# A change to a kernel

A Trainium2 kernel in Tile. Each change is traced through the code before it is run; then its result is given, and at the end why.

## The kernel

This version passes the check below. Parts that the changes do not touch are left out, as marked.

~~~python
import math
from collections import deque
from contextlib import ExitStack
import concourse.bass as bass
import concourse.tile as tile
from concourse import mybir
from concourse._compat import with_exitstack
F32 = mybir.dt.float32
BF = mybir.dt.bfloat16
I32 = mybir.dt.int32
U16 = mybir.dt.uint16
U32 = mybir.dt.uint32
AF = mybir.ActivationFunctionType
OP = mybir.AluOpType
AX = mybir.AxisListType
DVE = mybir.EngineType.DVE
PSUM = bass.MemoryType.PSUM
DRAM = bass.MemoryType.DRAM
P = 128
D = 256
HEADS = 4
HD = 32
NE = 8
EPS = 1e-5
SLOPE = 0.01
G = 4
RING = 16
W = D + 1
AHEAD = 8
MSGS = 32
STOP = object()
@with_exitstack
def gps_kernel(ctx: ExitStack, tc: tile.TileContext, x, src, dst, wlr, bl, wq, wk, wv,
               w_out, b_out, rw, w1, b1, w2, b2, out):
    nc = tc.nc
    N = x.shape[0]
    E = src.shape[0]
    NB = (N + P - 1) // P
    tail = N - (NB - 1) * P
    EP = max(p for p in range(1, P + 1) if E % p == 0)
    EC = E // EP
    NCH = max(c for c in range(1, 6) if EC % c == 0)
    CW = EC // NCH
    NS = (E + NB * (P - 1)) // P
    groups = [(b, min(G, NB - b)) for b in range(0, NB, G)]
    falling = [(max(NB - r - G, 0), min(G, NB - r)) for r in range(0, NB, G)]
    NG = len(groups)
    NC = (NS + P - 1) // P
    FAR = 1 << 21
    def ends_by(r):
        p = 1 - math.sqrt((NB - r) * P / (NB * P)) if r < NB else 1.0
        spread = math.sqrt(E * p * (1 - p)) / P
        return int(E * p / P + r / 2 + 4.5 * math.hypot(spread, math.sqrt(r / 12)) + 2)
    due = [min(ends_by(min(r + G, NB)), NS) for r in range(0, NB, G)]
    consts = ctx.enter_context(tc.tile_pool(name="consts", bufs=1))
    dram = ctx.enter_context(tc.tile_pool(name="dram", bufs=1, space=DRAM))
    edges = dram.tile([E + P, 2], I32, name="edges")
    y_tab = [dram.tile([NB * P, D], F32, name=f"y{i}") for i in range(3)]
    z_tab = [dram.tile([NB * P, D], F32, name=f"z{i}") for i in range(3)]
    q_tab = dram.tile([P, NB * P], F32, name="q_tab")
    def rows(t, b, n):
        return t[b * P:(b + n) * P, :].rearrange("(j p) d -> p j d", p=P)
    def load_x(t, b, n):
        if b + n < NB or tail == P:
            nc.sync.dma_start(t[:, :n, :], rows(x, b, n))
            return
        nc.vector.memset(t, 0.0)
        if n > 1:
            nc.sync.dma_start(t[:, :n - 1, :], rows(x, b, n - 1))
        nc.sync.dma_start(t[:tail, n - 1, :], x[N - tail:N, :])
    def spread(t):
        return bass.AP(tensor=t.tensor, offset=t.offset,
                       ap=[[0, P], [D, t.shape[0]], [1, D]])
    diff = consts.tile([P, P], I32, name="diff")
    nc.gpsimd.iota(diff, pattern=[[1, P]], base=0, channel_multiplier=-1)
    ident = consts.tile([P, P], F32, name="ident")
    nc.vector.tensor_scalar(ident, diff, 0.0, None, op0=OP.is_equal)
    cols = consts.tile([P, P], F32, name="cols")
    nc.gpsimd.iota(cols, pattern=[[1, P]], base=0, channel_multiplier=0,
                   allow_small_or_imprecise_dtypes=True)
    ones = consts.tile([P, P], F32, name="ones")
    nc.vector.memset(ones, 1.0)
    due_sb = consts.tile([1, NG], F32, name="due_sb")
    for g in range(NG):
        nc.gpsimd.memset(due_sb[:, g:g + 1], float(due[g]))
    eps = consts.tile([P, 1], F32, name="eps")
    nc.vector.memset(eps, EPS)
    bl_sb = consts.tile([P, 3, D], F32, name="bl_sb")
    bo_sb = consts.tile([P, 1, D], F32, name="bo_sb")
    cw_sb = consts.tile([P, D], F32, name="cw_sb")
    slot_stack = ctx.enter_context(ExitStack())
    slotp = slot_stack.enter_context(tc.tile_pool(name="slotp", bufs=1, side="right"))
    where = slotp.tile([1, NS], I32, name="where")
    other = slotp.tile([1, 1], I32, name="other")
    src_of = slotp.tile([P, NC * P], I32, name="src_of")
    dst_of = slotp.tile([P, NC * P], F32, name="dst_of")
    def layer_norm(pool, o, t, n):
        st = pool.tile([P, G, nc.vector.BN_STATS_DIM], F32, name="st")
        mv = pool.tile([P, G, nc.vector.BN_AGGR_DIM], F32, name="mv")
        for j in range(n):
            nc.vector.bn_stats(st[:, j, :], t[:, j, :])
            nc.vector.bn_aggr(mv[:, j, :], st[:, j, :])
        rs = pool.tile([P, G], F32, name="rs")
        nc.scalar.activation(rs[:, :n], mv[:, :n, 1], AF.Sqrt, bias=eps)
        nc.vector.reciprocal(rs[:, :n], rs[:, :n])
        for j in range(n):
            nc.vector.tensor_scalar(o[:, j, :], t[:, j, :], mv[:, j, 0:1], rs[:, j:j + 1],
                                    op0=OP.subtract, op1=OP.mult)
    def linear(psum, bufs, pool, layer, w, hT, b, n):
        for j in range(n):
            if j % 2 == 0:
                yz = pool.tile([P, 2, 2 * D], F32, name="yz")
            p = psum.tile([P, 2 * D], F32, name="p_mm", tag="p_mm", bufs=bufs)
            for k in range(2):
                nc.tensor.matmul(p, hT[:, k, j * P:(j + 1) * P], w[:, k, :],
                                 start=(k == 0), stop=(k == 1))
            nc.scalar.copy(yz[:, j % 2, :D], p[:, :D])
            nc.vector.tensor_add(yz[:, j % 2, D:], p[:, D:], bl_sb[:, layer, :])
            if j % 2 == 1 or j == n - 1:
                m = j % 2 + 1
                nc.sync.dma_start(rows(y_tab[layer], b + j + 1 - m, m), yz[:, :m, :D])
                nc.sync.dma_start(rows(z_tab[layer], b + j + 1 - m, m), yz[:, :m, D:])
            yield
    with ExitStack() as first:
        keep = first.enter_context(tc.tile_pool(name="keep", bufs=1))
        sort = first.enter_context(tc.tile_pool(name="sort", bufs=1))
        work = first.enter_context(tc.tile_pool(name="work", bufs=2))
        psum = first.enter_context(tc.tile_pool(name="psum1", bufs=1, space=PSUM))
        blk = sort.tile([EP, EC], BF, name="blk")
        val = sort.tile([EP, EC, 2], I32, name="val")
        def blocks_of(o, t, lo):
            nc.vector.tensor_scalar(lo, t, P - 1, None, op0=OP.bitwise_and)
            nc.vector.tensor_scalar(t, t, 7, None, op0=OP.logical_shift_right)
            nc.vector.tensor_scalar(o, t, float(NB), None, op0=OP.min)
            nc.vector.scalar_tensor_tensor(t, o, float(P), lo, op0=OP.mult, op1=OP.add)
        for c in range(NCH):
            s = slice(c * CW, (c + 1) * CW)
            dst_i = work.tile([EP, CW], I32, name="dst_i", tag="t0")
            nc.sync.dma_start(dst_i, dst.rearrange("(p c) -> p c", p=EP)[:, s])
            src_i = work.tile([EP, CW], I32, name="src_i", tag="t1")
            nc.scalar.dma_start(src_i, src.rearrange("(p c) -> p c", p=EP)[:, s])
            lo = work.tile([EP, CW], I32, name="lo", tag="t2", bufs=1)
# ... lines 143 to 145 left out
        fill = sort.tile([P, 2], I32, name="fill")
# ... lines 147 to 151 left out
        nxt_i = sort.tile([EP, 1], I32, name="nxt_i")
        nc.vector.memset(nxt_i, FAR)
        nc.sync.dma_start(nxt_i[:EP - 1], dst.rearrange("(p c) -> p c", p=EP)[1:, 0:1])
        nxt = sort.tile([EP, 1], BF, name="nxt")
        nxt_lo = sort.tile([EP, 1], I32, name="nxt_lo")
        blocks_of(nxt, nxt_i, nxt_lo)
        falls = sort.tile([EP, NCH + 1], F32, name="falls")
        for c in range(NCH):
            s = slice(c * CW, min((c + 1) * CW, EC - 1))
            less = work.tile([EP, CW], BF, name="less", tag="eq")
# ... lines 162 to 165 left out
        fall = sort.tile([EP, 1], F32, name="fall")
        nc.vector.tensor_reduce(fall, falls, AX.X, OP.max)
        p_fall = psum.tile([1, 1], F32, name="p_fall", tag="p_sm")
        nc.tensor.matmul(p_fall, fall, ones[:EP, 0:1], start=True, stop=True)
        fall_i = sort.tile([1, 1], I32, name="fall_i")
# ... lines 171 to 173 left out
        def place_all():
            n_of = sort.tile([EP, NCH, NB + 1], F32, name="n_of")
            for c in range(NCH):
                for b in range(NB + 1):
                    eq = work.tile([EP, CW], BF, name="eq0", tag="eq")
# ... lines 179 to 181 left out
            n_all = sort.tile([EP, NB + 1], F32, name="n_all")
# ... lines 183 to 186 left out
            upper = sort.tile([P, P], F32, name="upper")
            nc.vector.tensor_scalar(upper, diff, 0.0, None, op0=OP.is_gt)
            p_tot = psum.tile([P, NB + 1], F32, name="p_tot", tag="p_sm")
            nc.tensor.matmul(p_tot, ones[:EP, :], n_all, start=True, stop=True)
            ends = sort.tile([EP, NB + 1], F32, name="ends_e")
            nc.vector.tensor_tensor_scan(ends, ones[:EP, :NB + 1], p_tot[:EP], 0.0,
                                         op0=OP.mult, op1=OP.add)
            base = [sort.tile([EP, NB + 1], F32, name=f"base{c}") for c in range(NCH)]
            nc.vector.tensor_sub(base[0], ends, p_tot[:EP])
            nc.vector.tensor_scalar(base[0], base[0], -1.0, None, op0=OP.add)
            p_ear = psum.tile([P, NB + 1], F32, name="p_ear", tag="p_sm")
# ... lines 198 to 201 left out
            ones_w = sort.tile([EP, CW], U16, name="ones_w")
            nc.vector.memset(ones_w, 1)
            for c in range(NCH):
                s = slice(c * CW, (c + 1) * CW)
                pos = work.tile([EP, CW], F32, name="pos", tag="t0")
                nc.vector.memset(pos, 0.0)
                for b in range(NB + 1):
                    eq = work.tile([EP, CW], U16, name="eq", tag="eq")
                    nc.vector.tensor_scalar(eq, blk[:, s], float(b), None, op0=OP.is_equal)
                    run = work.tile([EP, CW], F32, name="run", tag="t1")
# ... lines 212 to 214 left out
                at = work.tile([EP, CW], I32, name="at", tag="t2", bufs=1)
# ... lines 216 to 228 left out
        NK = (E + P - 1) // P
        first_of = sort.tile([P, 1], F32, name="first_of")
        nc.gpsimd.iota(first_of, pattern=[[0, 1]], base=0, channel_multiplier=P,
                       allow_small_or_imprecise_dtypes=True)
        first_r = sort.tile([P, NB + 1], F32, name="first_r")
        nc.gpsimd.iota(first_r, pattern=[[P, NB + 1]], base=0, channel_multiplier=0,
                       allow_small_or_imprecise_dtypes=True)
        KC = (NK + P - 1) // P
        samp_i = sort.tile([P, KC], I32, name="samp_i")
# ... lines 238 to 243 left out
        samp = sort.tile([P, KC], F32, name="samp")
        nc.vector.tensor_copy(samp, samp_i)
        p_lt = psum.tile([P, 1], F32, name="p_lt", tag="p_sm")
        for c in range(KC):
            past = work.tile([P, NB + 1], F32, name="past_s", tag="past_c")
# ... lines 249 to 251 left out
        row0 = sort.tile([NB + 1, 1], F32, name="row0")
        nc.vector.tensor_scalar(row0, p_lt[:NB + 1], -1.0, 0.0, op0=OP.add, op1=OP.max)
        nc.vector.tensor_scalar(row0, row0, float(P), None, op0=OP.mult)
        row_i = sort.tile([NB + 1, 1], I32, name="row_i")
        nc.vector.tensor_copy(row_i, row0)
        near = sort.tile([NB + 1, P, 2], I32, name="near")
# ... lines 258 to 260 left out
        start_c = sort.tile([P, 1], F32, name="start_c")
        nc.vector.memset(start_c, 0.0)
        near_lt = sort.tile([NB + 1, P], F32, name="near_lt")
# ... lines 264 to 266 left out
        turn_i = sort.tile([P, NB + 1], I32, name="turn_i")
        nc.gpsimd.iota(turn_i, pattern=[[1, NB + 1]], base=-NB, channel_multiplier=1)
        turn = sort.tile([P, NB + 1], F32, name="turn")
        nc.vector.tensor_scalar(turn, turn_i, 0.0, None, op0=OP.is_equal)
        p_st = psum.tile([P, NB + 1], F32, name="p_st", tag="p_sm")
        nc.tensor.matmul(p_st, start_c.to_broadcast([P, P]), turn, start=True, stop=True)
        starts = sort.tile([P, NB + 1], F32, name="starts")
        nc.vector.tensor_copy(starts, p_st)
        n_i = sort.tile([P, NB], I32, name="n_i")
# ... lines 276 to 278 left out
        slots = sort.tile([P, NB], F32, name="slots")
        nc.vector.tensor_copy(slots, n_i)
        ends = sort.tile([P, NB], F32, name="ends")
        nc.vector.tensor_tensor_scan(ends, ones[:, :NB], slots, 0.0, op0=OP.mult, op1=OP.add)
        shift = sort.tile([P, NB], F32, name="shift")
# ... lines 284 to 286 left out
        step = sort.tile([P, NB], F32, name="step")
        nc.vector.memset(step[:, NB - 1:], float(FAR))
        nc.vector.tensor_sub(step[:, :NB - 1], shift[:, 1:], shift[:, :NB - 1])
        p_en = psum.tile([P, P], F32, name="p_en", tag="p_sm")
        nc.tensor.transpose(p_en[:NB, :], ends, ident)
        end_c = sort.tile([NB, 1], F32, name="end_c")
        nc.vector.tensor_copy(end_c, p_en[:NB, 0:1])
        for s0 in range(0, NS, 512):
            n = min(512, NS - s0)
            nums = work.tile([NB, 512], F32, name="nums", bufs=1)
            nc.gpsimd.iota(nums, pattern=[[1, 512]], base=s0, channel_multiplier=0,
                           allow_small_or_imprecise_dtypes=True)
            past = work.tile([NB, 512], F32, name="past", bufs=1)
            nc.vector.tensor_scalar(past, nums, end_c, None, op0=OP.is_ge)
            p_blk = psum.tile([1, 512], F32, name="p_blk", tag="p_sm")
# ... lines 302 to 304 left out
        late = sort.tile([1, 2 * NG], F32, name="late")
# ... lines 306 to 314 left out
        any_late = sort.tile([1, 1], F32, name="any_late")
        nc.vector.tensor_reduce(any_late, late, AX.X, OP.max)
        nc.vector.tensor_copy(other, any_late)
        slot_no = sort.tile([P, NC], F32, name="slot_no")
        nc.gpsimd.iota(slot_no, pattern=[[P, NC]], base=0, channel_multiplier=1,
                       allow_small_or_imprecise_dtypes=True)
        for c in range(NC):
            past = work.tile([P, NB], F32, name="past_c")
            nc.vector.tensor_scalar(past, ends, slot_no[:, c:c + 1], None, op0=OP.is_le)
            of = work.tile([P, 2], F32, name="of")
# ... lines 325 to 331 left out
            of_i = work.tile([P, 1], I32, name="of_i")
# ... lines 333 to 335 left out
            got = work.tile([P, P, 2], I32, name="got")
# ... lines 337 to 339 left out
            got_f = work.tile([P, 2, P], F32, name="got_f")
# ... lines 341 to 343 left out
            for t, to in ((0, src_of), (1, dst_of)):
                p_t = psum.tile([P, P], F32, name="p_t", tag="p_mm", bufs=5)
                nc.tensor.transpose(p_t, got_f[:, t, :], ident)
                nc.vector.tensor_copy(to[:, c * P:(c + 1) * P], p_t)
        wlr0 = keep.tile([P, 2, 2 * D], F32, name="wlr0")
        nc.scalar.dma_start(wlr0, wlr[:, 0])
        wq_sb = keep.tile([P, 2, HEADS * HD], F32, name="wq_sb")
        nc.scalar.dma_start(wq_sb, wq)
        wkv_sb = keep.tile([P, 2, 2, HEADS * HD], F32, name="wkv_sb")
        nc.scalar.dma_start(wkv_sb[:, :, 0, :], wk)
        nc.scalar.dma_start(wkv_sb[:, :, 1, :], wv)
        wo_sb = keep.tile([P, D], F32, name="wo_sb")
        nc.scalar.dma_start(wo_sb, w_out)
        key = keep.tile([P, NB, P], F32, name="key")
        value = keep.tile([P, NB, P + 1], F32, name="value")
        nc.vector.memset(value[:, :, P:], 1.0)
        tops = keep.tile([P, NG], F32, name="tops")
        for g, (b, n) in enumerate(groups):
            valid = min(N - b * P, n * P)
            xt = work.tile([P, G, D], F32, name="xt")
            load_x(xt, b, n)
            layer_norm(work, xt, xt, n)
            p_tr = psum.tile([P, 2, G * P], F32, name="p_tr", tag="p_tr")
# ... lines 367 to 370 left out
            xT = work.tile([P, 2, G * P], F32, name="xT")
            nc.scalar.copy(xT[:, :, :n * P], p_tr[:, :, :n * P])
            p_k = psum.tile([P, 2 * D], F32, name="p_k", tag="p_mm", bufs=5)
# ... lines 374 to 377 left out
            p_q = psum.tile([P, 2 * D], F32, name="p_q", tag="p_mm", bufs=5)
# ... lines 379 to 381 left out
            qT = work.tile([P, G * P], F32, name="qT")
            nc.scalar.activation(qT[:, :n * P], p_q[:, :n * P], AF.Copy, scale=HD ** -0.5)
            nc.scalar.dma_start(q_tab[:, b * P:(b + n) * P], qT[:, :n * P])
            for j in range(n):
                p_kv = psum.tile([P, 2, P], F32, name="p_kv", tag="p_mm", bufs=5)
# ... lines 387 to 393 left out
        top = keep.tile([P, 1], F32, name="top")
        nc.vector.reduce_max(top, tops, axis=AX.X)
        p_top = psum.tile([P, P], F32, name="p_top", tag="p_sm")
        nc.tensor.transpose(p_top, top.to_broadcast([P, P]), ident)
        top_r = keep.tile([P, 1, P], F32, name="top_r")
        nc.vector.tensor_copy(top_r[:, 0, :], p_top)
        p_ctx = psum.tile([P, P + 1], F32, name="p_ctx", tag="p_sm")
# ... lines 401 to 410 left out
        rsum = keep.tile([P, 1], F32, name="rsum")
        nc.vector.reciprocal(rsum, p_ctx[:, P:])
        ctx_bd = keep.tile([P, P], F32, name="ctx_bd")
# ... lines 414 to 417 left out
        p_ct = psum.tile([P, P], F32, name="p_ct", tag="p_sm")
        nc.tensor.transpose(p_ct, ctx_bd, ident)
        ctx_t = keep.tile([P, P], F32, name="ctx_t")
        nc.vector.tensor_copy(ctx_t, p_ct)
        p_cw = psum.tile([P, D], F32, name="p_cw", tag="p_sm")
        nc.tensor.matmul(p_cw, ctx_t, wo_sb, start=True, stop=True)
        nc.vector.tensor_copy(cw_sb, p_cw)
    def slot(layer, s, at, to_of, msgs, work, psum):
        w = W if layer == 0 else D
        msg = msgs[s % len(msgs)]
        nc.gpsimd.indirect_dma_start(
            out=msg[:, :D], out_offset=None, in_=y_tab[layer],
            in_offset=bass.IndirectOffsetOnAxis(ap=src_of[:, s:s + 1], axis=0))
        hot = work.tile([P, P], F32, name="hot", bufs=4)
        nc.vector.tensor_scalar(hot, cols, dst_of[:, s:s + 1], None, op0=OP.is_equal)
        p = psum.tile([P, W], F32, name="p_agg", bufs=2)
        nc.tensor.matmul(p[:, :w], hot, msg[:, :w], start=True, stop=True)
        to = to_of[:, bass.ds(at, w)]
        nc.vector.tensor_add(to, to, p[:, :w])
    def addresses(s, n, held):
        _, at = nc.values_load_multi_w_load_instructions(
            where[0:1, s:min(s + AHEAD, n)], engines=[DVE], min_val=0,
            max_val=(held - 1) * W, skip_runtime_bounds_check_because="clamped above")
        return at
    def finish(layer, b, n, sums, inv, work):
        r0 = NB - b - n
        if layer == 0:
            nc.vector.tensor_scalar(inv[:, r0:r0 + n], sums[:, :n, D], 1.0, None, op0=OP.max)
            nc.vector.reciprocal(inv[:, r0:r0 + n], inv[:, r0:r0 + n])
        h = work.tile([P, G, D], F32, name="h")
        nc.sync.dma_start(h[:, :n, :], rows(z_tab[layer], b, n))
        for j in range(n):
            i = n - 1 - j
            nc.vector.scalar_tensor_tensor(h[:, j, :], sums[:, i, :D],
                                           inv[:, r0 + i:r0 + i + 1], h[:, j, :],
                                           op0=OP.mult, op1=OP.add)
        nc.vector.memset(sums if layer == 0 else sums[:, :n, :D], 0.0)
        if layer == 2:
            nc.sync.dma_start(rows(z_tab[2], b, n), h[:, :n, :])
            return None
        nc.vector.scalar_tensor_tensor(h[:, :n, :], h[:, :n, :], SLOPE, h[:, :n, :],
                                       op0=OP.mult, op1=OP.max)
        return h
    def products(layer, b, n, h, wlr12, work, psum):
        hT = work.tile([P, 2, G * P], F32, name="hT")
        for k in range(2):
            p_tr = psum.tile([P, G * P], F32, name="p_tr2", tag="p_tr", bufs=1)
            for j in range(n):
                nc.tensor.transpose(p_tr[:, j * P:(j + 1) * P], h[:, j, k * P:(k + 1) * P], ident)
            nc.scalar.copy(hT[:, k, :n * P], p_tr[:, :n * P])
            yield
        yield from linear(psum, 2, work, layer + 1, wlr12[:, layer], hT, b, n)
    def softmaxed(b, n, e):
        work, psum = e.work, e.psum
        xt = work.tile([P, G, D], F32, name="x3")
        load_x(xt, b, n)
        o = work.tile([P, G, D], F32, name="o3")
        nc.sync.dma_start(o[:, :n, :], rows(z_tab[2], b, n))
        qT = work.tile([P, G * P], F32, name="q3")
        nc.sync.dma_start(qT[:, :n * P], q_tab[:, b * P:(b + n) * P])
        yield
        nc.vector.tensor_add(xt[:, :n, :], xt[:, :n, :], bo_sb.to_broadcast([P, n, D]))
        low = work.tile([P, G], F32, name="low")
        nc.vector.tensor_reduce(low[:, :n], o[:, :n, :], AX.X, OP.max, negate=True)
        tot = work.tile([P, G], F32, name="tot")
        for j in range(n):
            ex = work.tile([P, D], F32, name="ex", bufs=1)
# ... lines 485 to 487 left out
        yield
        nc.vector.tensor_sub(low[:, :n], low[:, :n], tot[:, :n])
        for j in range(n):
            p_mix = psum.tile([P, D], F32, name="p_mix", tag="p_sm")
            nc.tensor.matmul(p_mix, qT[:, j * P:(j + 1) * P], cw_sb, start=True, stop=True)
            nc.vector.scalar_tensor_tensor(o[:, j, :], o[:, j, :], low[:, j:j + 1], p_mix,
                                           op0=OP.add, op1=OP.add)
        nc.vector.tensor_add(xt[:, :n, :], xt[:, :n, :], o[:, :n, :])
        yield
        layer_norm(work, o, xt, n)
        yield
        tT = work.tile([P, 2, G * P], F32, name="tT")
        for k in range(2):
            p_tr = psum.tile([P, G * P], F32, name="p_tr3", tag="p_tr", bufs=1)
# ... lines 502 to 504 left out
        nc.vector.tensor_add(xt[:, :n, :], xt[:, :n, :], o[:, :n, :])
        yield
        p_r = psum.tile([P, G, NE], F32, name="p_r", tag="p_sm")
# ... lines 508 to 511 left out
        lg = work.tile([P, G, NE], F32, name="lg")
        nc.vector.tensor_copy(lg[:, :n], p_r[:, :n])
        mx = work.tile([P, G, 1], F32, name="mx")
# ... lines 515 to 517 left out
        yield
        v8 = work.tile([P, G, NE], F32, name="v8")
        i8 = work.tile([P, G, NE], U32, name="i8")
# ... lines 521 to 523 left out
        i8f = work.tile([P, G, NE], F32, name="i8f")
        nc.vector.tensor_copy(i8f[:, :n], i8[:, :n])
        den = work.tile([P, G, 1], F32, name="den")
# ... lines 527 to 529 left out
        comb = work.tile([P, G, NE], F32, name="comb")
        pick = work.tile([P, G, NE], F32, name="pick")
# ... lines 532 to 538 left out
        yield
        p_c = psum.tile([G * NE, P], F32, name="p_c", tag="p_sm")
        nc.tensor.transpose(p_c[:n * NE], comb[:, :n].rearrange("p j e -> p (j e)"), ident)
        combT = work.tile([G * NE, P], F32, name="combT")
        nc.vector.tensor_copy(combT[:n * NE], p_c[:n * NE])
        for j in range(n):
            p_b = psum.tile([P, D], F32, name="p_b", tag="p_sm")
            nc.tensor.matmul(p_b, combT[:n * NE], e.b2[:n * NE, j, :], start=True, stop=True)
            nc.vector.tensor_add(xt[:, j, :], xt[:, j, :], p_b)
        e.made[b] = xt, tT, comb
    def experts(b, n, e):
        work, psum = e.work, e.psum
        xt, tT, comb = e.made.pop(b)
        for i in range(NE):
            hT = work.tile([P, 2, G * P], F32, name="hT3")
            for m in range(2):
                p_h = psum.tile([P, G * P], F32, name="p_h", tag="p_mm", bufs=2)
                for k in range(2):
                    nc.tensor.matmul(p_h[:, :n * P], e.w1[:, i, k, m * P:(m + 1) * P],
                                     tT[:, k, :n * P], start=(k == 0), stop=(k == 1))
                nc.scalar.activation(hT[:, m, :n * P], p_h[:, :n * P], AF.Gelu,
                                     bias=e.b1[:, i, m:m + 1])
                yield
            for j in range(n):
                p_y = psum.tile([P, D], F32, name="p_y", bufs=2)
                for m in range(2):
                    nc.tensor.matmul(p_y, hT[:, m, j * P:(j + 1) * P], e.w2[:, i, m, :],
                                     start=(m == 0), stop=(m == 1))
                nc.vector.scalar_tensor_tensor(xt[:, j, :], p_y, comb[:, j, i:i + 1], xt[:, j, :],
                                               op0=OP.mult, op1=OP.add)
                if j % 2 == 1 or j == n - 1:
                    yield
        if b + n < NB or tail == P:
            nc.sync.dma_start(rows(out, b, n), xt[:, :n, :])
        else:
            if n > 1:
                nc.sync.dma_start(rows(out, b, n - 1), xt[:, :n - 1, :])
            nc.sync.dma_start(out[N - tail:N, :], xt[:tail, n - 1, :])
    class Experts:
        def __init__(self, big, work, psum):
            self.work, self.psum, self.made = work, psum, {}
            self.w1 = big.tile([P, NE, 2, D], F32, name="w1_sb")
            self.w2 = big.tile([P, NE, 2, D], F32, name="w2_sb")
            self.rw = big.tile([P, 2, NE], F32, name="rw_sb")
            nc.scalar.dma_start(self.rw, rw)
            self.b1 = big.tile([P, NE, 2], F32, name="b1_sb")
            nc.scalar.dma_start(self.b1, b1)
            self.b2 = big.tile([G * NE, G, D], F32, name="b2_sb")
            nc.vector.memset(self.b2, 0.0)
            for j in range(G):
                nc.scalar.dma_start(self.b2[j * NE:(j + 1) * NE, j, :], b2)
            for e in range(NE):
                nc.scalar.dma_start(self.w1[:, e], w1[:, e])
                nc.scalar.dma_start(self.w2[:, e], w2[:, e])
    def open_pool(stack, name, **kw):
        return stack.enter_context(tc.tile_pool(name=name, **{"bufs": 1, **kw}))
    def take_messages(lists, n):
        msgs = [lists.tile([P, W], F32, name=f"msg{i}") for i in range(n)]
        for msg in msgs:
            nc.vector.memset(msg[:, D:], 1.0)
        return msgs
    def one_by_one():
        with ExitStack() as stack:
            aggp = open_pool(stack, "agg")
            agg = aggp.tile([P, NB * W], F32, name="agg")
            aggv = agg.rearrange("p (b w) -> p b w", w=W)
            inv = aggp.tile([P, NB], F32, name="inv")
            nc.vector.memset(agg, 0.0)
            nc.vector.tensor_scalar(where, where, float(W), None, op0=OP.mult)
            with ExitStack() as inner:
                lists = open_pool(inner, "lists")
                work = open_pool(inner, "work2", bufs=2)
                psum = open_pool(inner, "psum2", space=PSUM)
                wlr12 = lists.tile([P, 2, 2, 2 * D], F32, name="wlr12")
                nc.sync.dma_start(wlr12, wlr[:, 1:])
                msgs = take_messages(lists, 8)
                for layer in range(3):
                    for s in range(NS):
                        if s % AHEAD == 0:
                            at = addresses(s, NS, NB)
                        slot(layer, s, at[s % AHEAD], agg, msgs, work, psum)
                    for b, n in falling:
                        r0 = NB - b - n
                        h = finish(layer, b, n, aggv[:, r0:r0 + n], inv, work)
                        if layer < 2:
                            for _ in products(layer, b, n, h, wlr12, work, psum):
                                pass
            with ExitStack() as inner:
                e = Experts(open_pool(inner, "big"), open_pool(inner, "work3", bufs=2),
                            open_pool(inner, "psum3", space=PSUM))
                for b, n in falling:
                    for _ in softmaxed(b, n, e):
                        pass
                    for _ in experts(b, n, e):
                        pass
    def on_the_way():
        with ExitStack() as stack:
            lists = open_pool(stack, "lists_w")
            work = open_pool(stack, "work_w", bufs=2)
            psum = open_pool(stack, "psum_w", space=PSUM)
            ring = lists.tile([P, RING * W], F32, name="ring")
            rings = ring.rearrange("p (b w) -> p b w", w=W)
            inv = lists.tile([P, NB], F32, name="inv_w")
            nc.vector.memset(ring, 0.0)
            nc.vector.tensor_scalar(where, where, RING - 1, None, op0=OP.bitwise_and)
            nc.vector.tensor_scalar(where, where, float(W), None, op0=OP.mult)
            wlr12 = lists.tile([P, 2, 2, 2 * D], F32, name="wlr12_w")
            nc.sync.dma_start(wlr12, wlr[:, 1:])
            msgs = take_messages(lists, MSGS)
            e = Experts(lists, work, psum)
            for layer in range(3):
                heads, tails, credit = deque(), deque(), 0.0
                def advance():
                    if layer < 2:
                        if heads and next(heads[0], STOP) is STOP:
                            heads.popleft()
                        return
                    if tails and next(tails[0], STOP) is STOP:
                        tails.popleft()
                    if heads and len(tails) < 2:
                        if next(heads[0][0], STOP) is STOP:
                            tails.append(experts(*heads.popleft()[1], e))
                g = 0
                for s in range(due[-1]):
                    if s % AHEAD == 0:
                        at = addresses(s, due[-1], RING)
                    slot(layer, s, at[s % AHEAD], ring, msgs, work, psum)
                    while g < NG and due[g] == s + 1:
                        b, n = falling[g]
                        i = (g * G) % RING
                        h = finish(layer, b, n, rings[:, i:i + n], inv, work)
                        heads.append(products(layer, b, n, h, wlr12, work, psum) if layer < 2
                                     else (softmaxed(b, n, e), (b, n)))
                        g += 1
                    advance()
                while heads or tails:
                    advance()
# ... lines 676 to 680 left out
    slot_stack.close()
def arrange(i):
    import numpy as np
    a = {k: np.asarray(v) for k, v in i.items()}
    def halves(w):
        return np.ascontiguousarray(np.swapaxes(w.reshape(2, P, *w.shape[1:]), 0, 1))
    gnn = [[a[f"L0_gnn_{t}{n}"] for t in ("Wl", "bl", "Wr")] for n in range(3)]
# ... lines 688 to 707 left out
def kernel(**inputs):
    import concourse.bacc as bacc
    from concourse.bass_utils import run_bass_kernel_spmd
    arrays = arrange(inputs)
    nc = bacc.Bacc("TRN2", target_bir_lowering=False, num_devices=1)
    args = [nc.dram_tensor(f"in_{k}", v.shape, mybir.dt.from_np(v.dtype), kind="ExternalInput").ap()
            for k, v in arrays.items()]
    out = nc.dram_tensor("out", arrays["x"].shape, F32, kind="ExternalOutput").ap()
    with tile.TileContext(nc) as tc:
        gps_kernel(tc, *args, out)
    r = run_bass_kernel_spmd(nc, [{f"in_{k}": v for k, v in arrays.items()}], core_ids=[0])
    return r.results[0]["out"]
~~~

## The check

Each version is built for the chip and then run in the instruction-level simulator with its race detector on. The run must end, and the outputs must be finite and agree with the reference within bounds. A version can fail by a data race, a semaphore race, a deadlock, NaN or inf, wrong values, a read of memory that it has not written, or a refusal by the build. The simulator fills memory that was never written with NaN and refuses most reads of bytes that still belong to an earlier tile. Tile gives a tile its slot at its first write; tiles of one tag take their slots in the order in which the code first writes them, while other ready work may be reordered; a deadlock over slots is found when the kernel is built.

## Change 1, to the kernel above

~~~diff
--- before.py
+++ after.py
@@ -28,7 +28,7 @@
 W = D + 1
 AHEAD = 8
 MSGS = 32
-STOP = object()
+SHARE = (1.2, 1.2, 1.05)
 @with_exitstack
 def gps_kernel(ctx: ExitStack, tc: tile.TileContext, x, src, dst, wlr, bl, wq, wk, wv,
                w_out, b_out, rw, w1, b1, w2, b2, out):
@@ -107,6 +107,14 @@
             nc.vector.tensor_scalar(o[:, j, :], t[:, j, :], mv[:, j, 0:1], rs[:, j:j + 1],
                                     op0=OP.subtract, op1=OP.mult)
     def linear(psum, bufs, pool, layer, w, hT, b, n):
+        yz, late = None, None
+        def evict(j, yz, p):
+            nc.scalar.copy(yz[:, j % 2, :D], p[:, :D])
+            nc.vector.tensor_add(yz[:, j % 2, D:], p[:, D:], bl_sb[:, layer, :])
+            if j % 2 == 1 or j == n - 1:
+                m = j % 2 + 1
+                nc.sync.dma_start(rows(y_tab[layer], b + j + 1 - m, m), yz[:, :m, :D])
+                nc.sync.dma_start(rows(z_tab[layer], b + j + 1 - m, m), yz[:, :m, D:])
         for j in range(n):
             if j % 2 == 0:
                 yz = pool.tile([P, 2, 2 * D], F32, name="yz")
@@ -114,13 +122,12 @@
             for k in range(2):
                 nc.tensor.matmul(p, hT[:, k, j * P:(j + 1) * P], w[:, k, :],
                                  start=(k == 0), stop=(k == 1))
-            nc.scalar.copy(yz[:, j % 2, :D], p[:, :D])
-            nc.vector.tensor_add(yz[:, j % 2, D:], p[:, D:], bl_sb[:, layer, :])
-            if j % 2 == 1 or j == n - 1:
-                m = j % 2 + 1
-                nc.sync.dma_start(rows(y_tab[layer], b + j + 1 - m, m), yz[:, :m, :D])
-                nc.sync.dma_start(rows(z_tab[layer], b + j + 1 - m, m), yz[:, :m, D:])
-            yield
+            if late:
+                evict(*late)
+            late = j, yz, p
+            yield 1.75
+        evict(*late)
+        yield 0.0
     with ExitStack() as first:
         keep = first.enter_context(tc.tile_pool(name="keep", bufs=1))
         sort = first.enter_context(tc.tile_pool(name="sort", bufs=1))
@@ -439,13 +446,11 @@
             where[0:1, s:min(s + AHEAD, n)], engines=[DVE], min_val=0,
             max_val=(held - 1) * W, skip_runtime_bounds_check_because="clamped above")
         return at
-    def finish(layer, b, n, sums, inv, work):
+    def finish(layer, b, n, sums, inv, work, h):
         r0 = NB - b - n
         if layer == 0:
             nc.vector.tensor_scalar(inv[:, r0:r0 + n], sums[:, :n, D], 1.0, None, op0=OP.max)
             nc.vector.reciprocal(inv[:, r0:r0 + n], inv[:, r0:r0 + n])
-        h = work.tile([P, G, D], F32, name="h")
-        nc.sync.dma_start(h[:, :n, :], rows(z_tab[layer], b, n))
         for j in range(n):
             i = n - 1 - j
             nc.vector.scalar_tensor_tensor(h[:, j, :], sums[:, i, :D],
@@ -465,7 +470,7 @@
             for j in range(n):
                 nc.tensor.transpose(p_tr[:, j * P:(j + 1) * P], h[:, j, k * P:(k + 1) * P], ident)
             nc.scalar.copy(hT[:, k, :n * P], p_tr[:, :n * P])
-            yield
+            yield 0.9
         yield from linear(psum, 2, work, layer + 1, wlr12[:, layer], hT, b, n)
     def softmaxed(b, n, e):
         work, psum = e.work, e.psum
@@ -475,8 +480,10 @@
         nc.sync.dma_start(o[:, :n, :], rows(z_tab[2], b, n))
         qT = work.tile([P, G * P], F32, name="q3")
         nc.sync.dma_start(qT[:, :n * P], q_tab[:, b * P:(b + n) * P])
-        yield
+        yield 0.0
+        yield 0.0
         nc.vector.tensor_add(xt[:, :n, :], xt[:, :n, :], bo_sb.to_broadcast([P, n, D]))
+        yield 0.0
         low = work.tile([P, G], F32, name="low")
         nc.vector.tensor_reduce(low[:, :n], o[:, :n, :], AX.X, OP.max, negate=True)
         tot = work.tile([P, G], F32, name="tot")
@@ -485,48 +492,69 @@
             nc.scalar.activation(ex, o[:, j, :], AF.Exp, bias=low[:, j:j + 1],
                                  accum_out=tot[:, j:j + 1])
         nc.scalar.activation(tot[:, :n], tot[:, :n], AF.Ln)
-        yield
-        nc.vector.tensor_sub(low[:, :n], low[:, :n], tot[:, :n])
+        p_mix = None
+        for j in range(n + 1):
+            if j:
+                if j == 1:
+                    yield 0.0
+                    nc.vector.tensor_sub(low[:, :n], low[:, :n], tot[:, :n])
+                i = j - 1
+                nc.vector.scalar_tensor_tensor(o[:, i, :], o[:, i, :], low[:, i:i + 1], p_mix,
+                                               op0=OP.add, op1=OP.add)
+            if j < n:
+                p_mix = psum.tile([P, D], F32, name="p_mix", tag="p_sm")
+                nc.tensor.matmul(p_mix, qT[:, j * P:(j + 1) * P], cw_sb, start=True, stop=True)
+                yield 0.45
+        nc.vector.tensor_add(xt[:, :n, :], xt[:, :n, :], o[:, :n, :])
+        yield 0.0
+        st = work.tile([P, G, nc.vector.BN_STATS_DIM], F32, name="st")
+        mv = work.tile([P, G, nc.vector.BN_AGGR_DIM], F32, name="mv")
         for j in range(n):
-            p_mix = psum.tile([P, D], F32, name="p_mix", tag="p_sm")
-            nc.tensor.matmul(p_mix, qT[:, j * P:(j + 1) * P], cw_sb, start=True, stop=True)
-            nc.vector.scalar_tensor_tensor(o[:, j, :], o[:, j, :], low[:, j:j + 1], p_mix,
-                                           op0=OP.add, op1=OP.add)
-        nc.vector.tensor_add(xt[:, :n, :], xt[:, :n, :], o[:, :n, :])
-        yield
-        layer_norm(work, o, xt, n)
-        yield
+            nc.vector.bn_stats(st[:, j, :], xt[:, j, :])
+            nc.vector.bn_aggr(mv[:, j, :], st[:, j, :])
+        rs = work.tile([P, G], F32, name="rs")
+        nc.scalar.activation(rs[:, :n], mv[:, :n, 1], AF.Sqrt, bias=eps)
+        yield 0.0
+        nc.vector.reciprocal(rs[:, :n], rs[:, :n])
+        for j in range(n):
+            nc.vector.tensor_scalar(o[:, j, :], xt[:, j, :], mv[:, j, 0:1], rs[:, j:j + 1],
+                                    op0=OP.subtract, op1=OP.mult)
+        yield 0.0
         tT = work.tile([P, 2, G * P], F32, name="tT")
         for k in range(2):
             p_tr = psum.tile([P, G * P], F32, name="p_tr3", tag="p_tr", bufs=1)
             for j in range(n):
                 nc.tensor.transpose(p_tr[:, j * P:(j + 1) * P], o[:, j, k * P:(k + 1) * P], ident)
             nc.scalar.copy(tT[:, k, :n * P], p_tr[:, :n * P])
+            yield 0.9
         nc.vector.tensor_add(xt[:, :n, :], xt[:, :n, :], o[:, :n, :])
-        yield
+        yield 0.0
         p_r = psum.tile([P, G, NE], F32, name="p_r", tag="p_sm")
         for j in range(n):
             for k in range(2):
                 nc.tensor.matmul(p_r[:, j, :], tT[:, k, j * P:(j + 1) * P], e.rw[:, k, :],
                                  start=(k == 0), stop=(k == 1))
+        yield 2.0
         lg = work.tile([P, G, NE], F32, name="lg")
         nc.vector.tensor_copy(lg[:, :n], p_r[:, :n])
         mx = work.tile([P, G, 1], F32, name="mx")
         nc.vector.tensor_reduce(mx[:, :n, 0], lg[:, :n], AX.X, OP.max)
         nc.vector.tensor_sub(lg[:, :n], lg[:, :n], mx[:, :n].to_broadcast([P, n, NE]))
         nc.scalar.activation(lg[:, :n], lg[:, :n], AF.Exp)
-        yield
+        yield 0.0
         v8 = work.tile([P, G, NE], F32, name="v8")
         i8 = work.tile([P, G, NE], U32, name="i8")
         for j in range(n):
             nc.vector.max(v8[:, j, :], lg[:, j, :])
             nc.vector.max_index(i8[:, j, :], v8[:, j, :], lg[:, j, :])
+        yield 0.0
         i8f = work.tile([P, G, NE], F32, name="i8f")
         nc.vector.tensor_copy(i8f[:, :n], i8[:, :n])
         den = work.tile([P, G, 1], F32, name="den")
         nc.vector.tensor_add(den[:, :n], v8[:, :n, 0:1], v8[:, :n, 1:2])
         nc.vector.reciprocal(den[:, :n], den[:, :n])
         nc.vector.tensor_mul(v8[:, :n, 0:2], v8[:, :n, 0:2], den[:, :n].to_broadcast([P, n, 2]))
+        yield 0.0
         comb = work.tile([P, G, NE], F32, name="comb")
         pick = work.tile([P, G, NE], F32, name="pick")
         nums = cols[:, :NE].rearrange("p (o e) -> p o e", o=1)
@@ -536,47 +564,108 @@
             nc.vector.tensor_mul(t[:, :n], t[:, :n],
                                  v8[:, :n, i:i + 1].to_broadcast([P, n, NE]))
         nc.vector.tensor_add(comb[:, :n], comb[:, :n], pick[:, :n])
-        yield
         p_c = psum.tile([G * NE, P], F32, name="p_c", tag="p_sm")
         nc.tensor.transpose(p_c[:n * NE], comb[:, :n].rearrange("p j e -> p (j e)"), ident)
+        yield 0.3
         combT = work.tile([G * NE, P], F32, name="combT")
         nc.vector.tensor_copy(combT[:n * NE], p_c[:n * NE])
-        for j in range(n):
-            p_b = psum.tile([P, D], F32, name="p_b", tag="p_sm")
-            nc.tensor.matmul(p_b, combT[:n * NE], e.b2[:n * NE, j, :], start=True, stop=True)
-            nc.vector.tensor_add(xt[:, j, :], xt[:, j, :], p_b)
-        e.made[b] = xt, tT, comb
-    def experts(b, n, e):
-        work, psum = e.work, e.psum
-        xt, tT, comb = e.made.pop(b)
-        for i in range(NE):
-            hT = work.tile([P, 2, G * P], F32, name="hT3")
-            for m in range(2):
-                p_h = psum.tile([P, G * P], F32, name="p_h", tag="p_mm", bufs=2)
-                for k in range(2):
-                    nc.tensor.matmul(p_h[:, :n * P], e.w1[:, i, k, m * P:(m + 1) * P],
-                                     tT[:, k, :n * P], start=(k == 0), stop=(k == 1))
-                nc.scalar.activation(hT[:, m, :n * P], p_h[:, :n * P], AF.Gelu,
-                                     bias=e.b1[:, i, m:m + 1])
-                yield
-            for j in range(n):
-                p_y = psum.tile([P, D], F32, name="p_y", bufs=2)
-                for m in range(2):
-                    nc.tensor.matmul(p_y, hT[:, m, j * P:(j + 1) * P], e.w2[:, i, m, :],
-                                     start=(m == 0), stop=(m == 1))
-                nc.vector.scalar_tensor_tensor(xt[:, j, :], p_y, comb[:, j, i:i + 1], xt[:, j, :],
-                                               op0=OP.mult, op1=OP.add)
-                if j % 2 == 1 or j == n - 1:
-                    yield
+        p_b = None
+        for j in range(n + 1):
+            if j:
+                nc.vector.tensor_add(xt[:, j - 1, :], xt[:, j - 1, :], p_b)
+            if j < n:
+                p_b = psum.tile([P, D], F32, name="p_b", tag="p_sm")
+                nc.tensor.matmul(p_b, combT[:n * NE], e.b2[:n * NE, j, :], start=True, stop=True)
+                yield 0.45
+        e.made.append((b, n, xt, tT, comb))
+        yield 0.0
+    def store(b, n, xt):
         if b + n < NB or tail == P:
             nc.sync.dma_start(rows(out, b, n), xt[:, :n, :])
         else:
             if n > 1:
                 nc.sync.dma_start(rows(out, b, n - 1), xt[:, :n - 1, :])
             nc.sync.dma_start(out[N - tail:N, :], xt[:tail, n - 1, :])
+    def expert_steps(e):
+        work, psum = e.work, e.psum
+        before, late, head, stored = [], [], None, None
+        def go_on():
+            nonlocal head
+            if head is None and e.ready and not e.made and not stored:
+                head = softmaxed(*e.ready.popleft(), e)
+            if head is None:
+                return -1.0
+            cost = next(head, None)
+            if cost is None:
+                head = None
+                return 0.0
+            return cost
+        def weigh():
+            while late:
+                p, xt, comb, i, j0, m = late.pop(0)
+                for j in range(j0, j0 + m):
+                    nc.vector.scalar_tensor_tensor(xt[:, j, :], p[:, j - j0, :], comb[:, j, i:i + 1],
+                                                   xt[:, j, :], op0=OP.mult, op1=OP.add)
+        def outer(half):
+            cost = 0.0
+            if before:
+                hT, b, n, xt, comb, i = before[0]
+                j0, m = 2 * half, min(2, n - 2 * half)
+                if m > 0:
+                    p = psum.tile([P, 2, D], F32, name="p_y", bufs=2)
+                    for j in range(j0, j0 + m):
+                        for k in range(2):
+                            nc.tensor.matmul(p[:, j - j0, :], hT[:, k, j * P:(j + 1) * P],
+                                             e.w2[:, i, k, :], start=(k == 0), stop=(k == 1))
+                    late.append((p, xt, comb, i, j0, m))
+                    cost = 0.9 * m
+                if half == 1:
+                    before.pop(0)
+            return cost
+        while True:
+            while not e.made:
+                cost = go_on()
+                if cost >= 0:
+                    yield cost
+                    continue
+                if before:
+                    for half in range(2):
+                        cost = outer(half)
+                        yield cost
+                        weigh()
+                    store(*stored)
+                    stored = None
+                elif e.last:
+                    return
+                else:
+                    yield -1.0
+            b, n, xt, tT, comb = e.made.popleft()
+            for i in range(NE):
+                hT = work.tile([P, 2, G * P], F32, name="hT3")
+                for m in range(2):
+                    p_h = psum.tile([P, G * P], F32, name="p_h", tag="p_mm", bufs=2)
+                    for k in range(2):
+                        nc.tensor.matmul(p_h[:, :n * P], e.w1[:, i, k, m * P:(m + 1) * P],
+                                         tT[:, k, :n * P], start=(k == 0), stop=(k == 1))
+                    nc.scalar.activation(hT[:, m, :n * P], p_h[:, :n * P], AF.Gelu,
+                                         bias=e.b1[:, i, m:m + 1])
+                    yield 0.43 * n
+                    weigh()
+                    cost = outer(m)
+                    yield cost
+                    weigh()
+                    if i == 0 and m == 1 and stored:
+                        store(*stored)
+                        stored = None
+                    cost = go_on()
+                    if cost > 0:
+                        yield cost
+                before.append((hT, b, n, xt, comb, i))
+            stored = b, n, xt
     class Experts:
         def __init__(self, big, work, psum):
-            self.work, self.psum, self.made = work, psum, {}
+            self.work, self.psum = work, psum
+            self.ready, self.made, self.last = deque(), deque(), False
             self.w1 = big.tile([P, NE, 2, D], F32, name="w1_sb")
             self.w2 = big.tile([P, NE, 2, D], F32, name="w2_sb")
             self.rw = big.tile([P, 2, NE], F32, name="rw_sb")
@@ -619,18 +708,20 @@
                         slot(layer, s, at[s % AHEAD], agg, msgs, work, psum)
                     for b, n in falling:
                         r0 = NB - b - n
-                        h = finish(layer, b, n, aggv[:, r0:r0 + n], inv, work)
+                        h = work.tile([P, G, D], F32, name="h")
+                        nc.sync.dma_start(h[:, :n, :], rows(z_tab[layer], b, n))
+                        finish(layer, b, n, aggv[:, r0:r0 + n], inv, work, h)
                         if layer < 2:
                             for _ in products(layer, b, n, h, wlr12, work, psum):
                                 pass
             with ExitStack() as inner:
                 e = Experts(open_pool(inner, "big"), open_pool(inner, "work3", bufs=2),
                             open_pool(inner, "psum3", space=PSUM))
-                for b, n in falling:
-                    for _ in softmaxed(b, n, e):
-                        pass
-                    for _ in experts(b, n, e):
-                        pass
+                e.ready.extend(falling)
+                e.last = True
+                for _ in expert_steps(e):
+                    print("STEP", _, len(e.made), len(e.ready))
+                    pass
     def on_the_way():
         with ExitStack() as stack:
             lists = open_pool(stack, "lists_w")
@@ -646,33 +737,69 @@
             nc.sync.dma_start(wlr12, wlr[:, 1:])
             msgs = take_messages(lists, MSGS)
             e = Experts(lists, work, psum)
+            stack.enter_context(tc.manual_schedule())
+            last = due[-1]
             for layer in range(3):
-                heads, tails, credit = deque(), deque(), 0.0
-                def advance():
+                w = W if layer == 0 else D
+                hots, sums, zs, jobs = {}, {}, {}, deque()
+                at = ()
+                def make_hot(s):
+                    hot = work.tile([P, P], F32, name="hot", bufs=6)
+                    nc.vector.tensor_scalar(hot, cols, dst_of[:, s:s + 1], None, op0=OP.is_equal)
+                    hots[s] = hot
+                def add(s):
+                    nonlocal at
+                    if s % AHEAD == 0:
+                        at = addresses(s, last, RING)
+                    to = ring[:, bass.ds(at[s % AHEAD], w)]
+                    nc.vector.tensor_add(to, to, sums.pop(s)[:, :w])
+                def complete(g):
+                    b, n = falling[g]
+                    i = (g * G) % RING
+                    h = finish(layer, b, n, rings[:, i:i + n], inv, work, zs.pop(g))
                     if layer < 2:
-                        if heads and next(heads[0], STOP) is STOP:
-                            heads.popleft()
-                        return
-                    if tails and next(tails[0], STOP) is STOP:
-                        tails.popleft()
-                    if heads and len(tails) < 2:
-                        if next(heads[0][0], STOP) is STOP:
-                            tails.append(experts(*heads.popleft()[1], e))
-                g = 0
-                for s in range(due[-1]):
-                    if s % AHEAD == 0:
-                        at = addresses(s, due[-1], RING)
-                    slot(layer, s, at[s % AHEAD], ring, msgs, work, psum)
-                    while g < NG and due[g] == s + 1:
-                        b, n = falling[g]
-                        i = (g * G) % RING
-                        h = finish(layer, b, n, rings[:, i:i + n], inv, work)
-                        heads.append(products(layer, b, n, h, wlr12, work, psum) if layer < 2
-                                     else (softmaxed(b, n, e), (b, n)))
+                        jobs.append(products(layer, b, n, h, wlr12, work, psum))
+                    else:
+                        e.ready.append((b, n))
+                if layer == 2:
+                    jobs.append(expert_steps(e))
+                credit, g = 0.0, 0
+                for s in range(2):
+                    make_hot(s)
+                for s in range(last + 2):
+                    if s < last:
+                        nc.gpsimd.indirect_dma_start(
+                            out=msgs[s % MSGS][:, :D], out_offset=None, in_=y_tab[layer],
+                            in_offset=bass.IndirectOffsetOnAxis(ap=src_of[:, s:s + 1], axis=0))
+                        if s + 2 < last:
+                            make_hot(s + 2)
+                        p = psum.tile([P, W], F32, name="p_agg", bufs=2)
+                        nc.tensor.matmul(p[:, :w], hots.pop(s), msgs[s % MSGS][:, :w],
+                                         start=True, stop=True)
+                        sums[s] = p
+                    if 1 <= s <= last:
+                        add(s - 1)
+                    for i, d in enumerate(due):
+                        if d - 12 == s or (s == 0 and d < 12):
+                            b, n = falling[i]
+                            zs[i] = work.tile([P, G, D], F32, name="h", bufs=3)
+                            nc.sync.dma_start(zs[i][:, :n, :], rows(z_tab[layer], b, n))
+                    while g < NG and due[g] + 1 == s:
+                        complete(g)
                         g += 1
-                    advance()
-                while heads or tails:
-                    advance()
+                    credit = min(credit + SHARE[layer], 4.0)
+                    while jobs and credit > 0:
+                        cost = next(jobs[0], None)
+                        if cost is None:
+                            jobs.popleft()
+                        elif cost < 0:
+                            break
+                        else:
+                            credit -= cost
+                e.last = True
+                while jobs:
+                    if next(jobs[0], None) is None:
+                        jobs.popleft()
     with tc.If(nc.values_load(other[0:1, 0:1], min_val=0, max_val=1,
                               skip_runtime_bounds_check_because="a flag") > 0) as chosen:
         one_by_one()
~~~

### Trace

1. Hunks in order.
- `STOP` gives way to `SHARE`.
- `linear`: eviction of `p_mm` tile j moves behind the matmuls of j+1 (tags `p_mm`, `yz`).
- `finish` takes `h` from the caller; its load leaves.
- `products` yields costs.
- `softmaxed`: the readers of `p_mix`, `p_r`, `p_c`, `p_b` (tag `p_sm`) move behind yields; layer norm is inlined; `e.made` becomes a deque.
- `experts` becomes `store` plus `expert_steps`; `p_y` grows to [P, 2, D], bufs=2.
- `Experts` gains `ready` and `last`.
- `one_by_one` loads `h` itself and drains `expert_steps`.
- `on_the_way`: `tc.manual_schedule()`, `hot` bufs=6, `h` bufs=3 loaded 12 slots early, ring add one slot late, credit pacing, `e.last = True`.

2. `linear`, n=4, `p_mm` bufs=2 from `products`. Order: mm p0; mm p1, evict 0; mm p2, evict 1; mm p3, evict 2; evict 3. Does p2 want a slot whose reader comes later? It takes p0's slot, and `evict(*late)` for j=0 stands in trip 1. At j=2 a second `yz` is named while evict 1 still uses the first, passed inside `late`; bufs=2 holds both. For n=1 the trailing `evict(*late)` stores m=1.

3. `finish` and `h`. `one_by_one` drops the return value and passes `h`. The leaky step is `scalar_tensor_tensor(h[:, :n, :], h[:, :n, :], SLOPE, h[:, :n, :], ...)`, in place, so `h` carries the result. `h[:, :n, :]` is written by the caller's DMA before the first read in both paths.

4. `p_sm`, one slot, in `softmaxed`. j=0: matmul p_mix0, yield; j=1: yield, `tensor_sub(low...)`, read of p_mix0, then p_mix1 is named. j=n reads the last. `p_b` follows the same pattern, and `p_r`, `p_c` are copied out before the next `p_sm` tile. Could a second generator take `p_sm` during a yield? `go_on` holds a single `head`, and the expert steps use `p_mm` and `p_y`. The cross-engine order on these banks comes from tile dependencies.

5. PSUM in `psum_w`. `p_y` [P, 2, 256] f32 is 2048 bytes, one bank. Banks: `p_agg` 2, `p_tr` 1, `p_mm` 2, `p_sm` 1, `p_y` 2, total 8 of 8. Two groups share the `p_y` bank: j0 with k=0,1, then j0+1 with k=0,1. The Trainium skill, "PSUM — Partial Sum Buffer", states that a first matmul clears written-bits over the bank but no data. Group j0 has closed before the second `start=True`, so its sums stand.

6. `expert_steps` rotation. `before` holds one entry: appended after expert i, consumed by `outer(0)` and `outer(1)` during expert i+1, popped at half 1. `hT3` i+2 takes the slot of i, whose last read is in expert i+1. Each `outer` is followed by `weigh()`. For n≤2, half 1 has m≤0 and only pops. The store of group A comes at `i == 0 and m == 1` of group B, after the `weigh()` of A's expert 7. `not stored` delays the head of C until then, so `x3`, `tT`, `comb` keep at most two live tiles.

7. Slot loop. `p_agg` s is read by `add(s)` in trip s+1, after matmul s+1; matmul s+2 needs slot s, freed by then. `hot`: three live of six. `complete(g)` fires at s = due[g]+1; add(due[g]-1) came in trip due[g], so all slots of the group are in. One more slot, due[g], is added before the finish than in the old code. It harms only where its block wraps onto a ring entry not yet cleared; the `late` lines that bound this are left out. The range `last + 2` reaches s = last+1, where the final groups complete.

8. Tag `h`, bufs=3. Tile i lives from s = due[i]-12 to its last read: the transposes in `products`, or the `z_tab[2]` store. N and E are not printed. `ends_by` gives about E·r/(2·NB·P) + r/2 plus a margin for small r, with gaps that widen as r grows. A fourth `h` inside the window needs four `due` values within about 13 slots plus the job lag. The `min(..., NS)` cap can make late values equal, for few groups. This overrun is possible, not shown.

9. `e.last` across layers. It starts `False`. The line `e.last = True` sits inside `for layer in range(3)`, at the level of `credit, g = 0.0, 0`, so it runs at the end of layer 0, and no line resets it. In layer 2, `jobs.append(expert_steps(e))` precedes the slot loop.

10. Layer 2, s=0. `credit` = min(0+1.05, 4) > 0, so `next(jobs[0], None)` starts the generator. `e.made` is empty. `go_on`: `e.ready` is empty, since `complete(0)` needs s = due[0]+1 ≥ 3; it returns -1.0. `before` is empty, `elif e.last: return` is taken, not `yield -1.0`. `next` returns None and `jobs.popleft()` removes the only job.

11. Consequence. Each `complete(g)` in layer 2 stores to `z_tab[2]` and appends to `e.ready`, which nothing consumes. The final `while jobs` is empty. `softmaxed` and `store` are never traced in `on_the_way`, so that path has no DMA into `out`. Steps 4 and 6 hold for `one_by_one` only, where `e.ready.extend(falling)` precedes the generator. `Experts` still loads weights that no instruction reads in this path; the Trainium skill does not say how such tiles are treated.

12. Which path runs. `tc.If(... other ... > 0)` selects `one_by_one` when `any_late` is set. `due` carries a margin of 4.5 spreads plus 2 on the expected ends, built so that ordinary edge lists are not late and `other` is 0. The comparison lines and the Else call are left out. On the path for 0, `out` is never written, and the simulator fills unwritten memory with NaN.

13. Space. `h` bufs 2→3 adds 4096 bytes, `hot` 4→6 adds 1024. Tiles of the untraced `softmaxed` and expert code (`x3`, `o3`, `q3`, `tT`, `hT3`) leave `work_w`, 8192 bytes for `x3` alone, so that branch shrinks. `p_sm` and `p_y` are not allocated there either. `one_by_one` loses `p_y` growth to bank padding.

14. Weighing. The early return of steps 9 to 11 is fixed at trace time and holds on every schedule whenever `on_the_way` runs: no instruction reads bad memory, the run ends, and the whole output stays unwritten. Ahead of it in time, but only possible: a slot deadlock on `h` (step 8) or a refusal tied to `tc.manual_schedule()`, whose behaviour is not printed. The extra add of step 7 would be hidden behind the missing output. A pass needs the inputs to select `one_by_one`. The forecast is NaN in `out`.

Verdict before the run: it produces NaN or inf (chance of passing: 7 in 100).

### Result

The version produced NaN or inf.

~~~text
output 0 (12500, 256): relative error nan (under 2e-2 is asked for); farthest at (0, 0): nan for -9.732139587402344; 3200000 of 3200000 elements are not finite
~~~

## Trying a fix

Steps 9 to 11 found it: `e.last = True`, set after layer 0, makes layer 2's `expert_steps` return at its first call, so `on_the_way` never stores to `out`. That accounts for all 3200000 elements of output 0 being non-finite, from (0, 0) on.

~~~diff
--- before.py
+++ after.py
@@ -797,5 +797,5 @@
                         else:
                             credit -= cost
-                e.last = True
+                e.last = layer == 2
                 while jobs:
                     if next(jobs[0], None) is None:
~~~

The flag stays false through layer 2's slot loop, so an idle generator yields -1.0 and survives; the drain then sets it and every group is stored. The expert code is now traced in `work_w`: its tiles join larger `h` and `hot`, a growth of 5120 bytes over the passing kernel. `p_sm`, `p_y` and `hT3` are read before reuse, and PSUM takes eight banks. Space and the later ring add of step 7 remain the risks. Chance of passing: 86 in 100.

The patched version passed the check.

The run confirms the cure: after this single edit in `on_the_way`, the kernel agrees with the reference. The patched version was not run on a chip. No order is added, and no overlap or part of the change is given up. The pass does not test other edge lists. Setting `e.last = False` beside `jobs.append(expert_steps(e))` would do as well. The try, like step 12, took it from left-out lines that `on_the_way` is the branch that runs.

## Why change 1 failed

A Python generator that has returned cannot be resumed, so it must not find the flag that ends it set and its queue empty while inputs are still to come. Here `elif e.last: return` reads a field of `e`, which is created once, outside `for layer in range(3)`. The old branch had no such flag: each layer made fresh `heads` and `tails` and drained them until both were empty. A chip would be harmed too: by the code, this branch had no DMA into `out`.

The trace in hindsight. Steps 9 and 10 decided it, by following `e.last` from layer 0 to the early `return`. One count was off for the failing version: step 5 gave `psum_w` 8 of 8 banks, but this version never names `p_sm` or `p_y` there, as step 13 notes, so it uses 5; the 8 holds for the patched version.

Step 12 rested on left-out lines for the branch taken. The pass settles it: the patch changes only `on_the_way`, so that is the branch that ran. Step 7 left the ring bound to the unprinted `late` lines, and step 8 lacked N and E.

The failing version already built with no slot deadlock on `h` and no refusal of `tc.manual_schedule()` or of the unread expert weights, which settles those doubts of steps 8, 11 and 14 for it. The patched version keeps `h` at bufs=3 and the extra add before `complete(g)`, and it agrees with the reference in the simulator for these inputs. Its pass also shows that the expert tiles fit in `work_w`.

To carry over. When a change drives a generator from a queue and ends it by a flag on a shared object, find every line that sets the flag and its loop level, then run by hand each `next` that can find the queue empty, the first included. Confirm that each branch still traces a store to the output.
